# A change to a kernel

A Trainium2 kernel in raw Bass. Each change is traced through the code before it is run; then its result is given, and at the end why.

## The kernel

This version passes the check below. Parts that the changes do not touch are left out, as marked.

~~~python
import numpy as np
import concourse.bass as bass
from concourse import mybir
from contextlib import ExitStack
F32 = mybir.dt.float32
F32R = mybir.dt.float32r
BF16 = mybir.dt.bfloat16
ALU = mybir.AluOpType
ACT = mybir.ActivationFunctionType
AX = mybir.AxisListType
B, C, H, W = 8, 128, 256, 256
HW = H * W
H2, W2 = H // 2, W // 2
HW2 = H2 * W2
GRP = 4
NG = C // GRP
EPS = 1e-5
BANK = 512
TAPS = 9
BN_W = 6
V_BC1, V_BN1G, V_BN1B, V_DWB, V_GNG, V_GNB, V_PW1B, V_PW2B = range(8)
V_BC2, V_BN2G, V_BN2B, V_DWW = 8, 12, 16, 20
V_ALL = V_DWW + TAPS
K_ID = 0
K_G4 = K_ID + C
# ... lines 26 to 30 left out
K_QM = K_M48 + 48
K_ALL = K_QM + C // 16
# ... lines 33 to 35 left out
def shape_constants():
    k = np.zeros((128, K_ALL), np.float32)
    k[:, K_ID:K_ID + C] = np.eye(C)
# ... lines 39 to 41 left out
    for kh in range(4):
        k[:, K_TM + kh * 128:K_TM + (kh + 1) * 128] = p[:, None] - p[None, :] == kh - 2
    r = np.arange(96)
    m = np.arange(48)
    for kh in range(4):
        k[0:96, K_SM + kh * 48:K_SM + (kh + 1) * 48] = ((r[:, None] // 6 == m[None, :] // 3)
                                                        & (r[:, None] % 6 - m[None, :] % 3 == kh))
# ... lines 49 to 52 left out
class Chain:
    def __init__(self, engine, semaphore, base=0):
        self.engine, self.semaphore, self.base, self.n = engine, semaphore, base, 0
    def link(self, instruction):
        self.n += 1
        instruction.then_inc(self.semaphore, 1)
        self.engine.wait_ge(self.semaphore, self.base + self.n)
def build(nc, x, vec, wc1, pw1, pw2, wc2, kern, halo_k, const, out):
    z_d = nc.dram_tensor("z_scratch", (C, B, HW2), F32, kind="Internal").ap()
    u_d = nc.dram_tensor("u_scratch", (C, B, HW2), F32, kind="Internal").ap()
    y_d = nc.dram_tensor("y_scratch", (B, C, H, W), F32, kind="Internal").ap()
    with ExitStack() as keep:
        def sbk(name, shape, dt=F32):
            return keep.enter_context(nc.sbuf_tensor(name, shape, dt))
        V = sbk("vectors", [128, V_ALL])
        KR = sbk("blur_taps", [128, 16])
        neg_half = sbk("neg_half", [128, NG])
        x_gmean = sbk("x_group_mean", [128, B])
        x_cmean = sbk("x_channel_mean", [128, B])
        z_sum = sbk("z_sum", [128, B * CH1])
        z_sq = sbk("z_sq", [128, B * CH1])
        sem = lambda name: keep.enter_context(nc.semaphore(name))
        keepers = dict(sem=sem, V=V, KR=KR, neg_half=neg_half,
                       x_gmean=x_gmean, x_cmean=x_cmean, z_sum=z_sum, z_sq=z_sq)
        phase_conv1(nc, keepers, x, vec, wc1, kern, halo_k, const, z_d)
        K = sbk("constants", [128, K_ALL])
# ... lines 79 to 93 stand in the diff
RES = 20
STR = 4
AGAIN = CH1 - RES
ZP = 6
ZT = 2
LINKS1 = 5
CONV_ORDER = "aaaaraaaaaaaaarrraarraaararrarrr"
LOAD_ORDER = "sssssaaarsasraaaasrraaararssasasarrraaaraarr"
def numbered(order):
    seen = {}
    out = []
    for kind in order:
        out.append((kind, seen.get(kind, 0)))
        seen[kind] = seen.get(kind, 0) + 1
    return out
def chunk_of(kind, i):
    return AGAIN + i if kind == "a" else i
CONVS = numbered(CONV_ORDER)
CONV_AT = {item: q for q, item in enumerate(CONVS)}
COUNTS = [item for item in numbered(LOAD_ORDER) if item[0] != "r"]
COUNT_AT = {item: q for q, item in enumerate(COUNTS)}
STREAM = [item for item in numbered(LOAD_ORDER) if item[0] != "a"]
STREAM_AT = {item: q for q, item in enumerate(STREAM)}
FILLS0 = AGAIN // STR
FILLS = 2 * AGAIN // STR
def phase_conv1(nc, kp, x, vec, wc1, kern, halo_k, const, z_d):
    V = kp["V"]
    CW = ROWS1 * W
    ZW = CW // 4
    with ExitStack() as ctx:
        sb = lambda name, shape, dt=F32: ctx.enter_context(nc.sbuf_tensor(name, shape, dt))
        ps = lambda name, shape: ctx.enter_context(nc.psum_tensor(name, shape, F32))
        sem = kp["sem"]
        home = sb("x_resident", [128, RES, CW])
        flow = sb("x_stream", [128, STR, CW])
        stats = sb("x_stats", [128, CH1 * CW // BANK, BN_W])
# ... lines 130 to 135 left out
        mv = sb("x_mean_var", [128, 2])
# ... lines 137 to 141 left out
        bias = sb("z_bias", [128, 1])
        zp = [ps(f"z_psum{i}", [128, ZW]) for i in range(ZP)]
        small = ps("small1", [128, 4])
# ... lines 145 to 155 left out
        s_rs = sem("rstd_ready")
# ... lines 157 to 163 left out
        zv = z_d.rearrange("c b n -> b c n")
        block = ctx.enter_context(nc.Block())
        def wait_loaded(engine, b, kind, i, last):
            if kind == "a":
                engine.wait_ge(s_home[i], b * 16 + 16)
                return
            if last:
                at = i
                engine.wait_ge(s_flow[at % STR], (FILLS0 + (B - 1) * FILLS + at // STR + 1) * 16)
            else:
                at = STREAM_AT[(kind, i)]
                batch = b if kind == "r" else b - 1
                engine.wait_ge(s_flow[at % STR], batch * (FILLS * 16) + (FILLS0 + at // STR + 1) * 16)
        @block.sync
        def _(sp):
            for dst, src in ((g4[:], const[:, K_G4:K_G4 + C]), (V[:], vec), (w_sub, wc1), (kp["KR"][:], kern)):
                sp.dma_start(dst, src).then_inc(s_const, 16)
            def fetch(b, kind, i, slot):
                dst, done = (home[:, i, :], s_home[i]) if kind == "a" else (flow[:, slot, :], s_flow[slot])
                c0 = chunk_of(kind, i) * CW
                sp.dma_start(dst, xv[bass.ds(b, 1), :, c0:c0 + CW].rearrange("b c n -> c (b n)")).then_inc(done, 16)
            def wait_taken(b, less, kind, i):
                if kind == "s":
                    sp.wait_ge(s_stat, b * CH1 - less * CH1 + COUNT_AT[(kind, i)] + 1)
                else:
                    sp.wait_ge(s_conv, b * CH1 - less * CH1 + CONV_AT[(kind, i)] + 1)
# ... lines 190 to 194 left out
            def body(b, first):
                nxt = b + 1
                now = nxt - 1
                for kind, i in numbered(LOAD_ORDER):
                    into, less = (now, 0) if kind == "r" else (nxt, 1)
                    if kind == "a":
                        wait_taken(into, less, "a", i)
                        fetch(into, kind, i, 0)
                        continue
                    at = STREAM_AT[(kind, i)]
                    if at >= STR:
                        before = STREAM[at - STR]
                        wait_taken(into, less - (before[0] == "s"), *before)
                    elif first:
                        wait_taken(into, less, *flowing[at - STR])
                    else:
                        before = STREAM[at - STR]
                        wait_taken(into, less + (before[0] != "s"), *before)
                    fetch(into, kind, i, at % STR)
# ... lines 214 to 224 left out
        def _(pool):
            pool.memset(kp["neg_half"][:], -0.5).then_inc(s_set, 1)
            pool.wait_ge(s_set, 1)
            with pool.Fori(0, B) as b:
                pool.wait_ge(s_ve, b + 1)
                nc.gpsimd.tensor_tensor(rs[:], ve[:], kp["neg_half"][:, 0:1], ALU.pow).then_inc(s_rs, 1)
        @block.vector
        def _(dve):
            dve.wait_ge(s_const, 16 * 4)
            pair = w_sub.rearrange("p (a b) o -> p a b o", b=2)
            nc.vector.tensor_tensor(t_ab[:, 0:2, :], pair[:, :, 0, :], pair[:, :, 1, :], ALU.add).then_inc(s_prep, 1)
            nc.vector.tensor_tensor(t_ab[:, 2:4, :], pair[:, :, 0, :], pair[:, :, 1, :], ALU.subtract).then_inc(s_prep, 1)
# ... lines 237 to 239 left out
            nc.vector.tensor_tensor(wp[:, :, 0, :], tp[:, :, 0, :], tp[:, :, 1, :], ALU.add).then_inc(s_prep, 1)
            nc.vector.tensor_tensor(wp[:, :, 1, :], tp[:, :, 0, :], tp[:, :, 1, :], ALU.subtract).then_inc(s_prep, 1)
            dve.wait_ge(s_prep, 4)
            nc.vector.tensor_scalar(w_ph[:], w_ph[:], 0.5, None, ALU.mult).then_inc(s_prep, 1)
            dve.wait_ge(s_prep, 5)
            def count(b, q, prologue):
# ... lines 246 to 250 left out
                at = i if kind == "a" else STREAM_AT[(kind, i)] % STR
                at = i % STR if kind == "s" and prologue else at
                for k in range(CW // BANK):
                    piece = (home if kind == "a" else flow)[:, at, k * BANK:(k + 1) * BANK]
                    ins = nc.vector.bn_stats(stats[:, q * (CW // BANK) + k, :], piece)
                ins.then_inc(s_stat, 1)
            def fold(b):
                dve.wait_ge(s_stat, b * CH1 + CH1)
                nc.vector.memset(waiter[:], 0.0)
                nc.vector.bn_aggr(mv[:], stats[:].rearrange("p a b -> p (a b)")).then_inc(s_mv, 1)
# ... lines 261 to 266 left out
                ch.link(nc.vector.scalar_tensor_tensor(d[:], d[:], d[:], mv[:, 1:2], ALU.mult, ALU.add))
                ch.link(nc.vector.tensor_copy(negb[:], small[:, 0:1]))
                nc.vector.tensor_copy(mv[:, 1:2], d[:]).then_inc(s_mv, 1)
                dve.wait_ge(s_avg, b * 2 + 2)
                nc.vector.tensor_scalar(ve[:], small[:, 1:2], EPS, None, ALU.add).then_inc(s_ve, 1)
                dve.wait_ge(s_rs, b + 1)
                nc.vector.tensor_scalar(w_f[:], w_ph[:], rs[:], None, ALU.mult).then_inc(s_fold, 1)
                dve.wait_ge(s_bmm, b + 1)
                dve.wait_ge(s_sq, b * CH1 + ZP)
                nc.vector.tensor_scalar(bias[:], small[:, 2:3], -1.0, None, ALU.mult).then_inc(s_bias, 1)
                assert ch.n == LINKS1
            for q in range(CH1):
                count(0, q, True)
            with dve.Fori(0, B - 1) as b:
# ... lines 281 to 285 left out
        def _(pe):
            pe.wait_ge(s_const, 16 * 4)
            def body(b, last):
                pe.wait_ge(s_mv, b * 2 + 1)
                nc.tensor.matmul(small[:, 0:1], g4[:], mv[:, 0:1], start=True, stop=True).then_inc(s_avg, 1)
                pe.wait_ge(s_mv, b * 2 + 2)
                nc.tensor.matmul(small[:, 1:2], g4[:], mv[:, 1:2], start=True, stop=True).then_inc(s_avg, 1)
                pe.wait_ge(s_fold, b + 1)
                for p in range(4):
                    ins = nc.tensor.matmul(small[:, 2:3], w_f[:, p, :], negb[:], start=(p == 0), stop=(p == 3))
                ins.then_inc(s_bmm, 1)
                for q, (kind, i) in enumerate(CONVS):
                    wait_loaded(pe, b, kind, i, last)
                    pe.wait_ge(s_sq, b * CH1 + max(q, ZP - 1) + 1)
                    at = i if kind == "a" else (i if last else STREAM_AT[(kind, i)]) % STR
                    chunk = (home if kind == "a" else flow)[:, at, :]
                    px = chunk.rearrange("c (i a j e) -> c a e i j", a=2, e=2, j=W2)
                    for half in range(ZW // BANK):
                        rows = slice(half * 4, half * 4 + 4)
                        for p in range(4):
                            ins = nc.tensor.matmul(zp[q % ZP][:, half * BANK:(half + 1) * BANK],
                                                   w_f[:, p, :], px[:, p // 2, p % 2, rows, :],
                                                   start=(p == 0), stop=(p == 3))
                    ins.then_inc(s_conv, 1)
            with pe.Fori(0, B - 1) as b:
                body(b, False)
            body(B - 1, True)
        @block.scalar
        def _(act):
            act.sem_inc(s_sq, ZP)
            for i in range(ZT):
                act.sem_inc(s_zst[i], 16)
            with act.Fori(0, B) as b:
                act.wait_ge(s_bias, b + 1)
                for q, (kind, i) in enumerate(CONVS):
                    act.wait_ge(s_conv, b * CH1 + q + 1)
                    act.wait_ge(s_zst[q % ZT], b * 16 * (CH1 // ZT) + 16 * (q // ZT + 1))
                    nc.scalar.activation(zt[:, q % ZT, :], zp[q % ZP][:], ACT.Identity, bias=bias[:],
                                         accum_out=kp["z_sum"][:, bass.ds(b * CH1 + q, 1)]).then_inc(s_evac, 1)
                    act.wait_ge(s_evac, b * CH1 + q + 1)
                    nc.scalar.activation(zp[q % ZP][:], zp[q % ZP][:], ACT.Square, bias=bias[:],
                                         accum_out=kp["z_sq"][:, bass.ds(b * CH1 + q, 1)]).then_inc(s_sq, 1)
                    chunk = chunk_of(kind, i)
                    act.dma_start(zv[bass.ds(b, 1), :, chunk * ZW:(chunk + 1) * ZW].rearrange("b c n -> c (b n)"),
                                  zt[:, q % ZT, :]).then_inc(s_zst[q % ZT], 16)
            for i in range(ZT):
# ... lines 332 to 341 stand in the diff
LAG_GRAM = 3
LAG_DW = 3
LAG_TAPS = 4
LAG_LAST = 3
LAG_STATS = 5
AHEAD = 2
def phase_mix(nc, kp, pw1, pw2, const, z_d, u_d):
    K, V, n128, neg_half = kp["K"], kp["V"], kp["n128"], kp["neg_half"]
    gram = kp["gram"]
    with ExitStack() as ctx:
# ... lines 352 to 363 stand in the diff
        u_t = sb("u_tile", [128, 4, BANK])
        u_tr = sb("u_transposed", [128, 2, 4, C + 1])
# ... lines 366 to 384 stand in the diff
        s_pow = sem("pow_wanted2")
        s_rs = sem("rstd_ready2")
        s_bn1 = sem("bn1_ready")
        s_z = [sem(f"z_loaded{i}") for i in range(4)]
        s_h = sem("h_rows_ready")
        s_dw = sem("dw_psum_ready")
        s_pr = sem("tap_products_ready")
# ... lines 392 to 398 stand in the diff
        s_b1 = sem("pw1_bias_ready")
        s_p1 = sem("pw1_ready")
        s_g1 = sem("gelu1_ready")
        s_p2 = sem("pw2_ready")
        s_u = sem("u_ready")
        s_tr = sem("u_transposed_psum")
        s_ut = sem("u_transposed_sbuf")
        s_gm = sem("gram_step_done")
        s_gacc = sem("gram_added")
        s_ust = [sem(f"u_stored{i}") for i in range(4)]
# ... lines 409 to 467 stand in the diff
            lk = Chain(dve, s_lk)
            lk.link(nc.vector.memset(gram[:], 0.0))
            lk.link(nc.vector.reduce_sum(t[:, 0:1], kp["z_sum"][:], AX.X))
            lk.link(nc.vector.reduce_sum(t[:, 1:2], kp["z_sq"][:], AX.X))
            lk.link(nc.vector.tensor_scalar(t[:, 0:2], t[:, 0:2], 1.0 / N, None, ALU.mult))
            lk.link(nc.vector.tensor_tensor(t[:, 4:5], t[:, 0:1], t[:, 0:1], ALU.mult))
            lk.link(nc.vector.tensor_tensor(t[:, 4:5], t[:, 1:2], t[:, 4:5], ALU.subtract))
            nc.vector.tensor_scalar(t[:, 2:3], t[:, 4:5], EPS, None, ALU.add).then_inc(s_pow, 1)
            lk.link(nc.vector.tensor_tensor(t[:, 5:6], t[:, 0:1], V[:, V_BC1:V_BC1 + 1], ALU.add))
            lk.link(nc.vector.tensor_tensor(t[:, 6:7], V[:, V_BC1:V_BC1 + 1], t[:, 5:6], ALU.subtract))
            dve.wait_ge(s_rs, 1)
# ... lines 479 to 667 stand in the diff
XW = ROWS3 * W
XS = 4
US = 4
YS = 8
KS = 4
AHEAD3 = 2
LAG_SPLIT = 3
LAG_BLUR = 4
LAG_LOAD = AHEAD3 + 1
LAG_STORE = AHEAD3 + LAG_BLUR + 1
LAG_SEAM = LAG_STORE + 2
PADW = W + 4
QUAD = 4
NQ = NG // QUAD
LINKS_GN = 7
FIRST, SECOND, MIDDLE, DRAIN, END = range(5)
# ... lines 684 to 687 left out
def phase_tail(nc, kp, wc2, x, u_d, y_d, out):
    K, V, neg_half, gram, quarter = kp["K"], kp["V"], kp["neg_half"], kp["gram"], kp["quarter"]
    bn2_a, bn2_d, ll_sum, y_sq = kp["bn2_a"], kp["bn2_d"], kp["ll_sum"], kp["y_sq"]
    x_gmean, x_cmean, KR = kp["x_gmean"], kp["x_cmean"], kp["KR"]
    nm_b, rs_b = kp["nm_b"], kp["rs_b"]
    with ExitStack() as ctx:
        sb = lambda name, shape, dt=F32: ctx.enter_context(nc.sbuf_tensor(name, shape, dt))
        ps = lambda name, shape: ctx.enter_context(nc.psum_tensor(name, shape, F32))
        sem = kp["sem"]
# ... lines 697 to 704 left out
        u_t = sb("u_in", [128, US, UW])
# ... lines 706 to 734 left out
        small = cv[2]
        s_w = sem("conv2_weights_loaded")
# ... lines 737 to 740 left out
        s_rs = sem("rstd_ready3")
# ... lines 742 to 744 left out
        s_u = [sem(f"u_in_loaded{i}") for i in range(US)]
# ... lines 746 to 775 left out
        uv = u_d.rearrange("c b n -> b c n")
# ... lines 777 to 788 left out
        def _(sp):
# ... lines 790 to 832 left out
            def body(b, phase):
                for k in range(LAG_SEAM if phase == END else UNITS):
                    if phase <= MIDDLE:
                        load_unit(b, k)
                    if group_at(b, phase, k, LAG_LOAD) is not None:
                        load_group(b, k)
                    if group_at(b, phase, k, LAG_STORE) is not None:
                        store_group(b, k)
                    if group_at(b, phase, k, LAG_SEAM) is not None and (k - LAG_SEAM) % QUAD == QUAD - 1:
                        store_seam(b, k)
# ... lines 843 to 848 left out
        def _(pool):
# ... lines 850 to 857 left out
            def rests(b, phase, k):
                g = k - LAG_SPLIT
                h = g % 2
                at = b * NG - NG + g
# ... lines 862 to 876 left out
            def body(b, phase):
                for k in range(LAG_SPLIT if phase == END else UNITS):
                    if group_at(b, phase, k, LAG_SPLIT) is not None:
                        rests(b, phase, k)
                    if k == 1 and SECOND <= phase <= DRAIN:
                        pool.wait_ge(s_gve, b)
                        nc.gpsimd.tensor_tensor(st[:, 8:9], st[:, 7:8], neg_half[:, 0:1], ALU.pow).then_inc(s_grs, 1)
            phases(pool, body)
        @block.vector
        def _(dve):
# ... lines 887 to 906 left out
            for kw in range(4):
                for kh in range(4):
                    for to, first, cols in ((band, K_TM, 128), (sband, K_SM, 48)):
                        rows = 96 if to is sband else 128
# ... lines 911 to 942 left out
            def residual(b, k):
                i = k % XS
                dve.wait_ge(s_x[i], b * (16 * UNITS // XS) + 16 * (k // XS) + 16)
                dve.wait_ge(s_s2, b * UNITS + k + 1)
                nc.vector.scalar_tensor_tensor(x_t[:, i, :], d_t[:], 0.5, x_t[:, i, :],
                                               ALU.mult, ALU.add).then_inc(s_y, 1)
# ... lines 949 to 1103 left out
                def body(b, phase):
                    for k in range(LAG_BLUR if phase == END else UNITS):
                        if phase <= MIDDLE:
                            convolve(b, phase, k)
                        blurring = group_at(b, phase, k, LAG_BLUR) is not None
                        if blurring:
                            blur(b, k, 0, products)
                        if SECOND <= phase <= DRAIN and k == 1:
                            gn2_average(b, phase)
                        if SECOND <= phase <= DRAIN and k == 2:
                            gn2_tables(b, phase)
                        if blurring and (k - LAG_BLUR) % QUAD == QUAD - 1:
                            seam(b, phase, k, seam_products)
                        if blurring:
                            blur(b, k, 1, products)
# ... lines 1119 to 1181 left out
            def body(b, phase):
                for k in range(LAG_SPLIT if phase == END else UNITS):
                    if phase <= MIDDLE:
                        gelus(b, k)
                    if k >= 1 and phase <= MIDDLE:
                        finish(b, k - 1)
                    elif k == 0 and SECOND <= phase <= DRAIN:
                        finish(b - 1, UNITS - 1)
                    if group_at(b, phase, k, LAG_SPLIT) is not None:
                        split(b, phase, k)
                        if (k - LAG_SPLIT) % QUAD == 2:
                            split_seam(b, phase, k)
# ... lines 1194 to 1204 left out
        taps = a(L1_conv_kernel)[::-1, ::-1]
        rows = np.zeros((128, 4), np.float32)
# ... lines 1207 to 1235 left out
~~~

## The check

Each version is built for the chip and then run in the instruction-level simulator with its race detector on. The run must end, and the outputs must be finite and agree with the reference within bounds. A version can fail by a data race, a semaphore race, a deadlock, NaN or inf, wrong values, a read of memory that it has not written, or a refusal by the build. The simulator fills memory that was never written with NaN and refuses most reads of bytes that still belong to an earlier tile.

## Change 1, to the kernel above

~~~diff
--- before.py
+++ after.py
@@ -79,15 +79,15 @@
         n128 = sbk("mean_over_channels", [128, 128])
         quarter = sbk("quarter", [128, 128])
         gram = sbk("gram", [128, C + 1])
+        keepers.update(K=K, n128=n128, quarter=quarter, gram=gram)
+        phase_mix(nc, keepers, pw1, pw2, const, z_d, u_d)
         bn2_a = sbk("bn2_scale", [128, 4])
         bn2_d = sbk("bn2_shift", [128, 4])
         ll_sum = sbk("ll_sum", [128, B, 32])
         y_sq = sbk("y_sq", [128, B, 32])
         nm_b = sbk("neg_mean_all", [128, B * NG])
         rs_b = sbk("rstd_all", [128, B * NG])
-        keepers.update(K=K, n128=n128, quarter=quarter, gram=gram, bn2_a=bn2_a, bn2_d=bn2_d,
-                       ll_sum=ll_sum, y_sq=y_sq, nm_b=nm_b, rs_b=rs_b)
-        phase_mix(nc, keepers, pw1, pw2, const, z_d, u_d)
+        keepers.update(bn2_a=bn2_a, bn2_d=bn2_d, ll_sum=ll_sum, y_sq=y_sq, nm_b=nm_b, rs_b=rs_b)
         phase_tail(nc, keepers, wc2, x, u_d, y_d, out)
 ROWS1 = 8
 CH1 = H // ROWS1
@@ -332,10 +332,14 @@
                 act.wait_ge(s_zst[i], 16 + 16 * B * CH1 // ZT)
 R2 = BANK // W2
 STEPS = H2 // R2
+ALL2 = B * STEPS
 PE_TAPS = 2
 ACT_TAPS = 3
 DVE_TAPS = TAPS - PE_TAPS - ACT_TAPS
-LINKS_LN = 5
+BEHIND = 7
+LEAVE = STEPS + BEHIND
+BLOCKS = STEPS + 1 + BEHIND + 1
+O_SLOTS = STEPS + BEHIND - 3
 LAG_Z = 1
 LAG_TR = 1
 LAG_EVAC = 2
@@ -352,12 +356,12 @@
         sb = lambda name, shape, dt=F32: ctx.enter_context(nc.sbuf_tensor(name, shape, dt))
         ps = lambda name, shape: ctx.enter_context(nc.psum_tensor(name, shape, F32))
         sem = kp["sem"]
-        plane = sb("h_plane", [128, H2 + 2, W2 + 2])
-        o_buf = sb("depthwise_out", [128, STEPS, BANK])
+        plane = sb("h_ring", [128, 4 * BLOCKS + 2, W2 + 2])
+        o_buf = sb("depthwise_out", [128, O_SLOTS, BANK])
         z_in = sb("z_in", [128, 4, BANK])
         diag = sb("tap_diagonals", [128, PE_TAPS, C])
         w1 = sb("pw1_weights", [128, C])
-        w1f = sb("pw1_folded", [128, C])
+        w1f = sb("pw1_folded", [128, 2, C])
         w2 = sb("pw2_weights", [128, C])
         v_t = sb("gelu1_out", [128, 2, BANK])
         products = sb("tap_products", [128, 2, ACT_TAPS, BANK])
@@ -366,19 +370,20 @@
         bst = sb("o_stats", [128, STEPS, BN_W])
         mv = sb("o_mean_var", [128, 2])
         waiter = sb("waiter2", [128, 1])
-        t = sb("small_columns", [128, 8])
+        t = sb("small_columns", [128, 10])
         bn1_a = sb("bn1_scale", [128, 1])
         bn1_d = sb("bn1_shift", [128, 1])
-        b1 = sb("pw1_bias", [128, 1])
+        b1 = sb("pw1_bias", [128, 2])
         dw_p = [ps(f"dw_psum{i}", [128, BANK]) for i in range(2)]
-        p1_p = [ps(f"pw1_psum{i}", [128, BANK]) for i in range(2)]
+        p1_p = ps("pw1_psum", [128, BANK])
         p2_p = ps("pw2_psum", [128, BANK])
         tr_p = [ps(f"transpose_psum{i}", [128, BANK]) for i in range(2)]
         g_p = ps("gram_psum", [128, BANK])
-        small = g_p[:, 256:260]
+        small = ps("small2", [128, 4])
         s_w = sem("pw_weights_loaded")
-        s_k = sem("constants_loaded")
-        s_zero = sem("plane_zeroed")
+        s_id = sem("identity_loaded")
+        s_zero = sem("ring_edges_zeroed")
+        s_fill = sem("gap_rows_zeroed")
         s_lk = sem("vector_link2")
         s_lk_tap = sem("tap_link")
         s_lk_ln = sem("layer_norm_link")
@@ -392,7 +397,7 @@
         s_add = sem("tap_products_added")
         s_oo = sem("depthwise_complete")
         s_o = sem("o_stats_done")
-        s_lnm = sem("ln_means_wanted")
+        s_lnm = sem("ln_columns_ready")
         s_lna = sem("ln_average_ready")
         s_ln = sem("pw1_folded_ready")
         s_lnb = sem("pw1_bias_product")
@@ -409,59 +414,87 @@
         zv = z_d.rearrange("c b n -> b c n")
         uv = u_d.rearrange("c b n -> b c n")
         block = ctx.enter_context(nc.Block())
-        def tap(k, j):
+        def block_of(e):
+            return e // STEPS * (STEPS + 1) + e % STEPS
+        def tap(k, e):
             kh, kw = k // 3, k % 3
-            return plane[:, j * R2 + kh:j * R2 + kh + R2, kw:kw + W2]
-        def rows_of(j):
-            return plane[:, 1 + j * R2:1 + (j + 1) * R2, 1:1 + W2]
+            r = block_of(e) % BLOCKS * R2 + kh
+            return plane[:, r:r + R2, kw:kw + W2]
+        def rows_of(e):
+            r = 1 + block_of(e) % BLOCKS * R2
+            return plane[:, r:r + R2, 1:1 + W2]
+        def freed_by(at):
+            if at < BLOCKS:
+                return None
+            b, j = divmod(at - BLOCKS, STEPS + 1)
+            return b * STEPS + min(j, STEPS - 1)
+        def wait_rows(engine, e):
+            if e % STEPS == STEPS - 1:
+                engine.wait_ge(s_h, e + 1)
+                engine.wait_ge(s_fill, e // STEPS + 1)
+            else:
+                engine.wait_ge(s_h, e + 2)
         @block.sync
         def _(sp):
-            sp.dma_start(w1[:], pw1).then_inc(s_w, 16)
-            sp.dma_start(w2[:], pw2).then_inc(s_w, 16)
-            sp.dma_start(K[:], const).then_inc(s_k, 16)
-            def body(b, enters, leaves):
-                def load(j):
-                    sp.wait_ge(s_h, b * (STEPS + 1) + j + 1)
-                    sp.dma_start(z_in[:, j % 4, :],
-                                 zv[bass.ds(b, 1), :, j * BANK:(j + 1) * BANK].rearrange("b c n -> c (b n)")
-                                 ).then_inc(s_z[j % 4], 16)
-                def store(j):
-                    sp.wait_ge(s_u, (b - 1) * STEPS + j + 1)
-                    sp.dma_start(uv[bass.ds(b - 1, 1), :, j * BANK:(j + 1) * BANK].rearrange("b c n -> c (b n)"),
-                                 u_t[:, j % 4, :]).then_inc(s_ust[j % 4], 16)
-                for j in range(-AHEAD, STEPS):
-                    if enters and j + AHEAD < STEPS:
-                        load(j + AHEAD)
-                    if leaves and j >= 0:
-                        store(j)
-            body(0, True, False)
-            with sp.Fori(1, B) as b:
-                body(b, True, True)
-            body(B, False, True)
+            sp.dma_start(K[:, 0:C], const[:, 0:C]).then_inc(s_id, 16)
+            def load(e):
+                if e >= 4:
+                    sp.wait_ge(s_h, e - 3)
+                b, j = divmod(e, STEPS)
+                sp.dma_start(z_in[:, e % 4, :], zv[b, :, j * BANK:(j + 1) * BANK]).then_inc(s_z[e % 4], 16)
+            def store(l):
+                sp.wait_ge(s_u, l + 1)
+                b, j = divmod(l, STEPS)
+                sp.dma_start(uv[b, :, j * BANK:(j + 1) * BANK], u_t[:, l % 4, :]).then_inc(s_ust[l % 4], 16)
+            for p in range(-AHEAD, ALL2 + LEAVE):
+                if p + AHEAD < ALL2:
+                    load(p + AHEAD)
+                if p == 0:
+                    sp.dma_start(w1[:], pw1).then_inc(s_w, 16)
+                    sp.dma_start(w2[:], pw2).then_inc(s_w, 16)
+                    sp.dma_start(K[:, C:], const[:, C:]).then_inc(s_w, 16)
+                if p >= LEAVE:
+                    store(p - LEAVE)
+            sp.wait_ge(s_w, 48)
             for i in range(4):
-                sp.wait_ge(s_ust[i], 16 + 16 * B * STEPS // 4)
+                sp.wait_ge(s_ust[i], 16 * ALL2 // 4)
         @block.gpsimd
         def _(pool):
-            pool.memset(plane[:, 0:H2 + 2:H2 + 1, :], 0.0).then_inc(s_zero, 1)
-            pool.memset(plane[:, 1:H2 + 1, 0:W2 + 2:W2 + 1], 0.0).then_inc(s_zero, 1)
+            pool.memset(plane[:, 0:1, :], 0.0).then_inc(s_zero, 1)
+            pool.memset(plane[:, 1:4 * BLOCKS + 2, 0:W2 + 2:W2 + 1], 0.0).then_inc(s_zero, 1)
             pool.memset(u_tr[:, :, :, C:C + 1], 1.0).then_inc(s_zero, 1)
             pool.memset(n128[:], 1.0 / C).then_inc(s_zero, 1)
             pool.memset(kp["quarter"][:], 1.0 / GRP).then_inc(s_zero, 1)
+            def gap(b):
+                at = b * (STEPS + 1) + STEPS
+                last = freed_by(at)
+                if last is not None:
+                    pool.wait_ge(s_u, last + 1)
+                r = 1 + at % BLOCKS * R2
+                if at % BLOCKS == 0:
+                    pool.memset(plane[:, 4 * BLOCKS + 1, :], 0.0)
+                pool.memset(plane[:, r:r + R2, :], 0.0).then_inc(s_fill, 1)
             pool.wait_ge(s_pow, 1)
             nc.gpsimd.tensor_tensor(t[:, 3:4], t[:, 2:3], neg_half[:, 0:1], ALU.pow).then_inc(s_rs, 1)
-            with pool.Fori(0, B) as b:
-                for j in range(STEPS):
-                    pr = products[:, j % 2]
-                    for n in range(1, ACT_TAPS):
-                        pool.wait_ge(s_pr, (b * STEPS + j) * ACT_TAPS + n + 1)
-                        if n > 1:
-                            pool.wait_ge(s_add, (b * STEPS + j) * (ACT_TAPS - 1) + n - 1)
-                        nc.gpsimd.tensor_tensor(pr[:, 0, :], pr[:, 0, :], pr[:, n, :], ALU.add).then_inc(s_add, 1)
-                    pool.wait_ge(s_add, (b * STEPS + j + 1) * (ACT_TAPS - 1))
-                    pool.wait_ge(s_lk_tap, (b * STEPS + j + 1) * DVE_TAPS)
-                    nc.gpsimd.tensor_tensor(o_buf[:, j, :], o_buf[:, j, :], pr[:, 0, :], ALU.add).then_inc(s_oo, 1)
-                pool.wait_ge(s_pow, b + 2)
-                nc.gpsimd.tensor_tensor(t[:, 3:4], t[:, 2:3], neg_half[:, 0:1], ALU.pow).then_inc(s_rs, 1)
+            for e in range(ALL2 + 1):
+                b, j = divmod(e, STEPS)
+                if j == STEPS - 4:
+                    gap(b)
+                if j == 1 and b >= 1 or e == ALL2:
+                    pool.wait_ge(s_pow, b + 1)
+                    nc.gpsimd.tensor_tensor(t[:, 3:4], t[:, 2:3], neg_half[:, 0:1], ALU.pow).then_inc(s_rs, 1)
+                if e == ALL2:
+                    break
+                pr = products[:, e % 2]
+                for n in range(1, ACT_TAPS):
+                    pool.wait_ge(s_pr, e * ACT_TAPS + n + 1)
+                    if n > 1:
+                        pool.wait_ge(s_add, e * (ACT_TAPS - 1) + n - 1)
+                    nc.gpsimd.tensor_tensor(pr[:, 0, :], pr[:, 0, :], pr[:, n, :], ALU.add).then_inc(s_add, 1)
+                pool.wait_ge(s_add, (e + 1) * (ACT_TAPS - 1))
+                pool.wait_ge(s_lk_tap, (e + 1) * DVE_TAPS)
+                o = o_buf[:, e % O_SLOTS, :]
+                nc.gpsimd.tensor_tensor(o, o, pr[:, 0, :], ALU.add).then_inc(s_oo, 1)
         @block.vector
         def _(dve):
             N = float(B * HW2)
@@ -479,189 +512,195 @@
             lk.link(nc.vector.tensor_tensor(bn1_a[:], t[:, 3:4], V[:, V_BN1G:V_BN1G + 1], ALU.mult))
             nc.vector.scalar_tensor_tensor(bn1_d[:], t[:, 6:7], bn1_a[:], V[:, V_BN1B:V_BN1B + 1],
                                            ALU.mult, ALU.add).then_inc(s_bn1, 1)
-            dve.wait_ge(s_k, 16)
+            dve.wait_ge(s_id, 16)
             for k in range(PE_TAPS):
                 nc.vector.tensor_scalar(diag[:, k, :], K[:, K_ID:K_ID + C], V[:, V_DWW + k:V_DWW + k + 1],
                                         None, ALU.mult).then_inc(s_bn1, 1)
-            dve.wait_ge(s_w, 32)
-            for i in range(4):
-                dve.sem_inc(s_ust[i], 16)
-            def layer_norm(b):
-                ln = Chain(dve, s_lk_ln, b * LINKS_LN)
+            taps = Chain(dve, s_lk_tap)
+            def residual(l):
+                dve.wait_ge(s_p2, l + 1)
+                if l >= 4:
+                    dve.wait_ge(s_ust[l % 4], 16 * (l // 4))
+                    dve.wait_ge(s_tr, l - 3)
+                nc.vector.scalar_tensor_tensor(
+                    u_t[:, l % 4, :].rearrange("p (r c) -> p r c", c=W2),
+                    p2_p[:].rearrange("p (r c) -> p r c", c=W2), V[:, V_PW2B:V_PW2B + 1],
+                    rows_of(l), ALU.add, ALU.add).then_inc(s_u, 1)
+            def depthwise(e):
+                dve.wait_ge(s_dw, e + 1)
+                if e >= O_SLOTS:
+                    dve.wait_ge(s_p1, e - O_SLOTS + 1)
+                acc = dw_p[e % 2][:]
+                for n, k in enumerate(range(PE_TAPS, PE_TAPS + DVE_TAPS)):
+                    to = o_buf[:, e % O_SLOTS, :] if n == DVE_TAPS - 1 else acc
+                    taps.link(nc.vector.scalar_tensor_tensor(
+                        to.rearrange("p (r c) -> p r c", c=W2), tap(k, e),
+                        V[:, V_DWW + k:V_DWW + k + 1],
+                        acc.rearrange("p (r c) -> p r c", c=W2), ALU.mult, ALU.add))
+            def statistics(e):
+                dve.wait_ge(s_oo, e + 1)
+                nc.vector.bn_stats(bst[:, e % STEPS, :], o_buf[:, e % O_SLOTS, :]).then_inc(s_o, 1)
+            ln = Chain(dve, s_lk_ln)
+            def norm_columns(b):
                 dve.wait_ge(s_o, (b + 1) * STEPS)
                 nc.vector.memset(waiter[:], 0.0)
                 ln.link(nc.vector.bn_aggr(mv[:], bst[:].rearrange("p a b -> p (a b)")))
-                nc.vector.tensor_tensor(t[:, 0:1], mv[:, 0:1], V[:, V_DWB:V_DWB + 1], ALU.add).then_inc(s_lnm, 1)
-                dve.wait_ge(s_lna, b * 2 + 1)
-                dve.wait_ge(s_lnm, b * 2 + 1)
-                ln.link(nc.vector.tensor_tensor(t[:, 4:5], t[:, 0:1], small[:, 0:1], ALU.subtract))
-                ln.link(nc.vector.tensor_tensor(t[:, 5:6], V[:, V_DWB:V_DWB + 1], small[:, 0:1], ALU.subtract))
-                nc.vector.scalar_tensor_tensor(t[:, 1:2], t[:, 4:5], t[:, 4:5], mv[:, 1:2],
+                ln.link(nc.vector.tensor_tensor(t[:, 0:1], mv[:, 0:1], V[:, V_DWB:V_DWB + 1], ALU.add))
+                nc.vector.scalar_tensor_tensor(t[:, 1:2], t[:, 0:1], t[:, 0:1], mv[:, 1:2],
                                                ALU.mult, ALU.add).then_inc(s_lnm, 1)
-                dve.wait_ge(s_lna, b * 2 + 2)
-                nc.vector.tensor_scalar(t[:, 2:3], small[:, 1:2], EPS, None, ALU.add).then_inc(s_pow, 1)
+            def norm_variance(b):
+                dve.wait_ge(s_lna, b + 1)
+                ln.link(nc.vector.tensor_copy(t[:, 4:5], small[:, 0:1]))
+                ln.link(nc.vector.scalar_tensor_tensor(t[:, 5:6], t[:, 4:5], t[:, 4:5], small[:, 1:2],
+                                                       ALU.mult, ALU.subtract))
+                nc.vector.tensor_scalar(t[:, 2:3], t[:, 5:6], -1.0, EPS, ALU.mult, ALU.add).then_inc(s_pow, 1)
+                ln.link(nc.vector.tensor_tensor(t[:, 8:9], V[:, V_DWB:V_DWB + 1], t[:, 4:5], ALU.subtract))
+            def norm_fold(b):
                 dve.wait_ge(s_rs, b + 2)
                 ln.link(nc.vector.tensor_tensor(t[:, 6:7], t[:, 3:4], V[:, V_GNG:V_GNG + 1], ALU.mult))
-                ln.link(nc.vector.tensor_scalar(w1f[:], w1[:], t[:, 6:7], None, ALU.mult))
-                nc.vector.scalar_tensor_tensor(t[:, 7:8], t[:, 5:6], t[:, 6:7], V[:, V_GNB:V_GNB + 1],
+                ln.link(nc.vector.tensor_scalar(w1f[:, b % 2, :], w1[:], t[:, 6:7], None, ALU.mult))
+                nc.vector.scalar_tensor_tensor(t[:, 7:8], t[:, 8:9], t[:, 6:7], V[:, V_GNB:V_GNB + 1],
                                                ALU.mult, ALU.add).then_inc(s_ln, 1)
+            def norm_bias(b):
                 dve.wait_ge(s_lnb, b + 1)
-                nc.vector.tensor_tensor(b1[:], small[:, 2:3], V[:, V_PW1B:V_PW1B + 1], ALU.add).then_inc(s_b1, 1)
-                assert ln.n == LINKS_LN
-            def body(b, enters, leaves):
-                taps = Chain(dve, s_lk_tap, b * STEPS * DVE_TAPS)
-                def residual(j):
-                    dve.wait_ge(s_p2, (b - 1) * STEPS + j + 1)
-                    dve.wait_ge(s_ust[j % 4], (b - 1) * 16 * (STEPS // 4) + 16 * (j // 4 + 1))
-                    if j >= 4:
-                        dve.wait_ge(s_tr, (b - 1) * STEPS + j - 3)
-                    nc.vector.scalar_tensor_tensor(
-                        u_t[:, j % 4, :].rearrange("p (r c) -> p r c", c=W2),
-                        p2_p[:].rearrange("p (r c) -> p r c", c=W2), V[:, V_PW2B:V_PW2B + 1],
-                        rows_of(j), ALU.add, ALU.add).then_inc(s_u, 1)
-                def depthwise(j):
-                    dve.wait_ge(s_dw, b * STEPS + j + 1)
-                    acc = dw_p[j % 2][:]
-                    for n, k in enumerate(range(PE_TAPS, PE_TAPS + DVE_TAPS)):
-                        to = o_buf[:, j, :] if n == DVE_TAPS - 1 else acc
-                        taps.link(nc.vector.scalar_tensor_tensor(
-                            to.rearrange("p (r c) -> p r c", c=W2), tap(k, j),
-                            V[:, V_DWW + k:V_DWW + k + 1],
-                            acc.rearrange("p (r c) -> p r c", c=W2), ALU.mult, ALU.add))
-                def statistics(j):
-                    dve.wait_ge(s_oo, b * STEPS + j + 1)
-                    nc.vector.bn_stats(bst[:, j, :], o_buf[:, j, :]).then_inc(s_o, 1)
-                for j in range(STEPS + LAG_STATS):
-                    if leaves and j < STEPS:
-                        residual(j)
-                    if enters and LAG_TAPS <= j < STEPS + LAG_TAPS:
-                        depthwise(j - LAG_TAPS)
-                    if enters and j >= LAG_STATS:
-                        statistics(j - LAG_STATS)
-                if leaves:
-                    dve.wait_ge(s_gm, b * STEPS)
-                    nc.vector.tensor_tensor(gram[:], gram[:], g_p[:, 0:C + 1], ALU.add).then_inc(s_gacc, 1)
-                    dve.wait_ge(s_gacc, b)
-                if enters:
-                    layer_norm(b)
-            body(0, True, False)
-            with dve.Fori(1, B) as b:
-                body(b, True, True)
-            body(B, False, True)
+                nc.vector.tensor_tensor(b1[:, b % 2:b % 2 + 1], small[:, 2:3], V[:, V_PW1B:V_PW1B + 1],
+                                        ALU.add).then_inc(s_b1, 1)
+            def add_gram(b):
+                dve.wait_ge(s_gm, (b + 1) * STEPS)
+                nc.vector.tensor_tensor(gram[:], gram[:], g_p[:, 0:C + 1], ALU.add).then_inc(s_gacc, 1)
+                dve.wait_ge(s_gacc, b + 1)
+            dve.wait_ge(s_w, 48)
+            for p in range(LAG_TAPS, ALL2 + LEAVE + LAG_GRAM + 1):
+                l = p - LEAVE
+                b, j = divmod(p, STEPS)
+                if l >= STEPS and (l - LAG_GRAM - 1) % STEPS == STEPS - 1:
+                    add_gram((l - LAG_GRAM - 1) // STEPS)
+                if 0 <= l < ALL2:
+                    residual(l)
+                if j == LAG_STATS + 0 and 1 <= b:
+                    norm_variance(b - 1)
+                if j == LAG_STATS + 1 and 1 <= b:
+                    norm_bias(b - 1)
+                if p - LAG_TAPS < ALL2:
+                    depthwise(p - LAG_TAPS)
+                if j == LAG_STATS + 0 and 1 <= b:
+                    norm_fold(b - 1)
+                if 0 <= p - LAG_STATS < ALL2:
+                    statistics(p - LAG_STATS)
+                if j == LAG_STATS - 1 and 1 <= b:
+                    norm_columns(b - 1)
         @block.tensor
         def _(pe):
             pe.wait_ge(s_bn1, 1 + PE_TAPS)
-            pe.wait_ge(s_w, 32)
-            pe.wait_ge(s_k, 16)
             pe.wait_ge(s_zero, 5)
-            def body(b, enters, leaves):
-                c = b - 1
-                def taps_step(j):
-                    pe.wait_ge(s_h, 4 + b * (STEPS + 1) + j + 2)
-                    if j >= 2:
-                        pe.wait_ge(s_lk_tap, (b * STEPS + j - 1) * DVE_TAPS)
-                    for k in range(PE_TAPS):
-                        ins = nc.tensor.matmul(dw_p[j % 2][:], diag[:, k, :], tap(k, j),
-                                               start=(k == 0), stop=(k == PE_TAPS - 1))
-                    ins.then_inc(s_dw, 1)
-                def pw1_step(j):
-                    if j >= 2:
-                        pe.wait_ge(s_g1, c * STEPS + j - 1)
-                    nc.tensor.matmul(p1_p[j % 2][:], w1f[:], o_buf[:, j, :], start=True, stop=True).then_inc(s_p1, 1)
-                def pw2_step(j):
-                    pe.wait_ge(s_g1, c * STEPS + j + 1)
-                    if j >= 1:
-                        pe.wait_ge(s_u, c * STEPS + j)
-                    nc.tensor.matmul(p2_p[:], w2[:], v_t[:, j % 2, :], start=True, stop=True).then_inc(s_p2, 1)
-                def transpose_step(j):
-                    pe.wait_ge(s_u, c * STEPS + j + 1)
-                    if j >= 2:
-                        pe.wait_ge(s_ut, c * STEPS + j - 1)
-                    for q in range(4):
-                        ins = nc.tensor.transpose(tr_p[j % 2][:, q * C:(q + 1) * C],
-                                                  u_t[:, j % 4, q * C:(q + 1) * C], K[:, K_ID:K_ID + C])
-                    ins.then_inc(s_tr, 1)
-                def gram_step(j):
-                    pe.wait_ge(s_ut, c * STEPS + j + 1)
-                    for q in range(4):
-                        ins = nc.tensor.matmul(g_p[:, 0:C + 1], u_tr[:, j % 2, q, 0:C], u_tr[:, j % 2, q, :],
-                                               start=(j == 0 and q == 0), stop=(j == STEPS - 1 and q == 3))
-                    ins.then_inc(s_gm, 1)
-                if leaves:
-                    pe.wait_ge(s_b1, b)
-                    pw1_step(0)
-                for j in range(STEPS + LAG_DW):
-                    if leaves and j + 1 < STEPS:
-                        pw1_step(j + 1)
-                    if leaves and j < STEPS:
-                        pw2_step(j)
-                    if enters and j >= LAG_DW:
-                        taps_step(j - LAG_DW)
-                    if leaves and LAG_TR <= j < STEPS + LAG_TR:
-                        transpose_step(j - LAG_TR)
-                    if leaves and j >= LAG_GRAM:
-                        gram_step(j - LAG_GRAM)
-                if enters:
-                    pe.wait_ge(s_lnm, b * 2 + 1)
-                    nc.tensor.matmul(small[:, 0:1], n128[:], t[:, 0:1], start=True, stop=True).then_inc(s_lna, 1)
-                    pe.wait_ge(s_lnm, b * 2 + 2)
-                    nc.tensor.matmul(small[:, 1:2], n128[:], t[:, 1:2], start=True, stop=True).then_inc(s_lna, 1)
-                    pe.wait_ge(s_ln, b + 1)
+            def taps_step(e):
+                wait_rows(pe, e)
+                if e >= 2:
+                    pe.wait_ge(s_lk_tap, (e - 1) * DVE_TAPS)
+                for k in range(PE_TAPS):
+                    ins = nc.tensor.matmul(dw_p[e % 2][:], diag[:, k, :], tap(k, e),
+                                           start=(k == 0), stop=(k == PE_TAPS - 1))
+                ins.then_inc(s_dw, 1)
+            def pw2_step(l):
+                pe.wait_ge(s_g1, l + 1)
+                if l >= 1:
+                    pe.wait_ge(s_u, l)
+                nc.tensor.matmul(p2_p[:], w2[:], v_t[:, l % 2, :], start=True, stop=True).then_inc(s_p2, 1)
+            def pw1_step(l):
+                if l >= 1:
+                    pe.wait_ge(s_g1, l)
+                if l % STEPS == 0:
+                    pe.wait_ge(s_ln, l // STEPS + 1)
+                nc.tensor.matmul(p1_p[:], w1f[:, l // STEPS % 2, :], o_buf[:, l % O_SLOTS, :],
+                                 start=True, stop=True).then_inc(s_p1, 1)
+            def transpose_step(l):
+                pe.wait_ge(s_u, l + 1)
+                if l >= 2:
+                    pe.wait_ge(s_ut, l - 1)
+                for q in range(4):
+                    ins = nc.tensor.transpose(tr_p[l % 2][:, q * C:(q + 1) * C],
+                                              u_t[:, l % 4, q * C:(q + 1) * C], K[:, K_ID:K_ID + C])
+                ins.then_inc(s_tr, 1)
+            def gram_step(l):
+                j = l % STEPS
+                pe.wait_ge(s_ut, l + 1)
+                if j == 0 and l > 0:
+                    pe.wait_ge(s_gacc, l // STEPS)
+                for q in range(4):
+                    ins = nc.tensor.matmul(g_p[:, 0:C + 1], u_tr[:, l % 2, q, 0:C], u_tr[:, l % 2, q, :],
+                                           start=(j == 0 and q == 0), stop=(j == STEPS - 1 and q == 3))
+                ins.then_inc(s_gm, 1)
+            for p in range(LAG_DW, ALL2 + LEAVE + LAG_GRAM):
+                l = p - LEAVE
+                b, j = divmod(p, STEPS)
+                if p == LAG_DW + 1:
+                    pe.wait_ge(s_w, 48)
+                if 0 <= l < ALL2:
+                    pw2_step(l)
+                if 0 <= l + 1 < ALL2:
+                    pw1_step(l + 1)
+                if j == LAG_STATS and b >= 1:
+                    pe.wait_ge(s_lnm, b)
+                    nc.tensor.matmul(small[:, 0:2], n128[:], t[:, 0:2], start=True, stop=True).then_inc(s_lna, 1)
+                if j == LAG_STATS + 1 and b >= 1:
+                    pe.wait_ge(s_ln, b)
                     nc.tensor.matmul(small[:, 2:3], w1[:], t[:, 7:8], start=True, stop=True).then_inc(s_lnb, 1)
-            body(0, True, False)
-            with pe.Fori(1, B) as b:
-                body(b, True, True)
-            body(B, False, True)
+                if p - LAG_DW < ALL2:
+                    taps_step(p - LAG_DW)
+                if 0 <= l - LAG_TR < ALL2:
+                    transpose_step(l - LAG_TR)
+                if 0 <= l - LAG_GRAM:
+                    gram_step(l - LAG_GRAM)
         @block.scalar
         def _(act):
-            act.sem_inc(s_h, 4)
             act.wait_ge(s_bn1, 1)
             act.wait_ge(s_zero, 2)
-            def body(b, enters, leaves):
-                c = b - 1
-                def gelu_first(j):
-                    act.wait_ge(s_z[j % 4], b * 16 * (STEPS // 4) + 16 * (j // 4 + 1))
-                    if leaves:
-                        act.wait_ge(s_u, c * STEPS + j + 1)
-                    nc.scalar.activation(rows_of(j), z_in[:, j % 4, :].rearrange("p (r c) -> p r c", c=W2),
-                                         ACT.Gelu, scale=bn1_a[:], bias=bn1_d[:]).then_inc(s_h, 1)
-                def gelu_second(j):
-                    act.wait_ge(s_p1, c * STEPS + j + 1)
-                    if j >= 2:
-                        act.wait_ge(s_p2, c * STEPS + j - 1)
-                    nc.scalar.activation(v_t[:, j % 2, :], p1_p[j % 2][:], ACT.Gelu, bias=b1[:]).then_inc(s_g1, 1)
-                def evacuate(j):
-                    act.wait_ge(s_tr, c * STEPS + j + 1)
-                    if j >= 2:
-                        act.wait_ge(s_gm, c * STEPS + j - 1)
-                    nc.scalar.activation(u_tr[:, j % 2, :, 0:C], tr_p[j % 2][:].rearrange("p (q c) -> p q c", c=C),
-                                         ACT.Copy).then_inc(s_ut, 1)
-                def tap_last(j):
-                    act.wait_ge(s_h, 4 + b * (STEPS + 1) + j + 2)
-                    if j >= 2:
-                        act.wait_ge(s_oo, b * STEPS + j - 1)
-                    for n in range(ACT_TAPS):
-                        k = TAPS - ACT_TAPS + n
-                        nc.scalar.activation(products[:, j % 2, n, :].rearrange("p (r c) -> p r c", c=W2), tap(k, j),
-                                             ACT.Copy, scale=V[:, V_DWW + k:V_DWW + k + 1]).then_inc(s_pr, 1)
-                if leaves:
-                    act.wait_ge(s_b1, b)
-                for j in range(STEPS + LAG_LAST):
-                    if leaves and j < STEPS:
-                        gelu_second(j)
-                    if enters and LAG_Z <= j < STEPS + LAG_Z:
-                        gelu_first(j - LAG_Z)
-                        if j == STEPS:
-                            act.wait_ge(s_h, 4 + b * (STEPS + 1) + STEPS)
-                            act.sem_inc(s_h, 1)
-                    if leaves and LAG_EVAC <= j < STEPS + LAG_EVAC:
-                        evacuate(j - LAG_EVAC)
-                    if enters and j >= LAG_LAST:
-                        tap_last(j - LAG_LAST)
-            body(0, True, False)
-            with act.Fori(1, B) as b:
-                body(b, True, True)
-            body(B, False, True)
+            def gelu_first(e):
+                act.wait_ge(s_z[e % 4], 16 * (e // 4 + 1))
+                at = block_of(e)
+                last = freed_by(at)
+                if last is not None:
+                    act.wait_ge(s_u, last + 1)
+                rows = z_in[:, e % 4, :].rearrange("p (r c) -> p r c", c=W2)
+                if at % BLOCKS == BLOCKS - 1:
+                    nc.scalar.activation(plane[:, 0, 1:1 + W2], rows[:, R2 - 1, :], ACT.Gelu,
+                                         scale=bn1_a[:], bias=bn1_d[:])
+                if at % BLOCKS == 0 and at > 0:
+                    nc.scalar.activation(plane[:, 4 * BLOCKS + 1, 1:1 + W2], rows[:, 0, :], ACT.Gelu,
+                                         scale=bn1_a[:], bias=bn1_d[:])
+                nc.scalar.activation(rows_of(e), rows, ACT.Gelu, scale=bn1_a[:], bias=bn1_d[:]).then_inc(s_h, 1)
+            def gelu_second(l):
+                b = l // STEPS
+                act.wait_ge(s_p1, l + 1)
+                if l >= 2:
+                    act.wait_ge(s_p2, l - 1)
+                if l % STEPS == 0:
+                    act.wait_ge(s_b1, b + 1)
+                nc.scalar.activation(v_t[:, l % 2, :], p1_p[:], ACT.Gelu, bias=b1[:, b % 2:b % 2 + 1]).then_inc(s_g1, 1)
+            def evacuate(l):
+                act.wait_ge(s_tr, l + 1)
+                if l >= 2:
+                    act.wait_ge(s_gm, l - 1)
+                nc.scalar.activation(u_tr[:, l % 2, :, 0:C], tr_p[l % 2][:].rearrange("p (q c) -> p q c", c=C),
+                                     ACT.Copy).then_inc(s_ut, 1)
+            def tap_products(e):
+                wait_rows(act, e)
+                if e >= 2:
+                    act.wait_ge(s_oo, e - 1)
+                for n in range(ACT_TAPS):
+                    k = TAPS - ACT_TAPS + n
+                    nc.scalar.activation(products[:, e % 2, n, :].rearrange("p (r c) -> p r c", c=W2), tap(k, e),
+                                         ACT.Copy, scale=V[:, V_DWW + k:V_DWW + k + 1]).then_inc(s_pr, 1)
+            for p in range(LAG_Z, ALL2 + LEAVE + LAG_EVAC):
+                l = p - LEAVE
+                if 0 <= l < ALL2:
+                    gelu_second(l)
+                if p - LAG_Z < ALL2:
+                    gelu_first(p - LAG_Z)
+                if 0 <= l - LAG_EVAC:
+                    evacuate(l - LAG_EVAC)
+                if 0 <= p - LAG_LAST < ALL2:
+                    tap_products(p - LAG_LAST)
 ROWS3 = 8
 UNITS = H // ROWS3
 UW = ROWS3 * W // 4
~~~

### Trace

1. Hunks in order.
 - Keepers: `bn2_a`, `bn2_d`, `ll_sum`, `y_sq`, `nm_b`, `rs_b` are allocated after `phase_mix`.
 - Constants: `ALL2`, `BEHIND`, `LEAVE`, `BLOCKS`, `O_SLOTS`; `LINKS_LN` goes.
 - Buffers: `plane` becomes a ring, `o_buf` has `O_SLOTS` slots, `w1f` and `b1` double, `t` has 10 columns, `p1_p` becomes one bank, `small` gets its own bank. `s_k` becomes `s_id`; `s_fill` is new.
 - Helpers `block_of`, `freed_by`, `wait_rows`, then the sync queue, unrolled, with K loaded in two parts.
 - Pool: ring edges, `gap(b)`, unrolled tap sums, pow at `j == 1`.
 - Vector, tensor and scalar: one unrolled loop over p each, with the norm split into `norm_columns`, `norm_variance`, `norm_fold`, `norm_bias`.

2. Numbers. H2 = W2 = 128, R2 = 512/128 = 4, STEPS = 32, ALL2 = 256, LEAVE = 39, BLOCKS = 41, O_SLOTS = 36.

3. SBUF space, per partition. Ring 166·130·4 = 86320; `o_buf` 73728; `z_in` 8192; `diag` 1024; `w1`, `w1f`, `w2` 512+1024+512; `v_t` 4096; `products` 12288; `u_t` 8192; `u_tr` 4128; `bst` 768; small tensors 68. Sum: 200852. Keepers without K: 116+64+128+32+32+1024+1024+512+512+516 = 3960. K has at least 1016 columns by the visible widths (128+128+512+192+48+8), so 4064 bytes. Total: 208876. The Trainium skill's SBUF page gives about 208 KiB usable, so about 4,000 bytes remain. Lines 26 to 30 are left out and may widen K; two more 128-column tables would still leave about 2,900. Nothing printed overflows. The moved keepers (4128 bytes) are not read in `phase_mix`.

4. PSUM: dw 2, p1 1, p2 1, tr 2, g 1, small 1 = 8 banks. That fills the 8 banks exactly.

5. Ring reuse: can a slot be overwritten while read? `gelu_first(e)` waits `s_u >= last + 1`, where `last` is 41 blocks back. For e = 40, at = 41, slot 0, last = 0, so `s_u >= 1`. Residual 0 runs on vector at p = 39, long after the taps of elements 0 and 1. Across two gaps e − last is 39, so ACT at p = last + 40 waits for a residual whose `gelu_second(last)` was issued at ACT p = last + 39. No cycle.

6. Wrap rows. Block 40 (e = 39) writes row 0 with no `freed_by` wait, since at < 41. Is row 0 still read by taps of element 0? ACT has already passed `act.wait_ge(s_oo, e - 1)` for e = 36, so 35 tap sums are complete, and those follow `s_lk_tap` and `s_dw`. Ordered. Row 165 is written by e = 40, and tap 39 waits `s_h >= 41`. Gap blocks are at 32, 65, 98, 131, 164, 197, 230 and 263. Only 164 is slot 0, where `pool.memset(plane[:, 4 * BLOCKS + 1, :], 0.0)` supplies the zero row; none falls on slot 40.

7. Gap fill: for b = 1, at = 65, freed 24, wait `s_u >= 25`. Pool stands before element 60; residual 24 on vector is at p = 63 and needs sums only through 57. It can proceed. Taps 63 wait `s_fill >= 2`; the next element follows on the same engines.

8. `o_buf`: depthwise 36 reuses slot 0 after `s_p1 >= 1`. PE issues `pw1_step(0)` at p = 38, vector needs it at p = 40. `pw1_step(0)` needs `s_ln >= 1`, from vector p = 37. The single `p1_p` is guarded by `pe.wait_ge(s_g1, l)`. Closed.

9. Norm for the first batch: p = 36 is (b, j) = (1, 4), `norm_columns(0)` after `statistics(31)`, with `s_o >= 32` met. At p = 37 PE waits `s_lnm >= 1` and makes both averages; vector reads them, pow runs on Pool at e = 33 with `s_pow >= 2`, and the fold follows. At p = 38 the bias. A middle batch, c = 3, has p = 132 and needs `s_o >= 128`, met by statistics 127 in the same trip. `b1` and `w1f` slots are reused two batches later, after the residuals and `s_p1` waits that cover their readers.

10. Norm in the last trips. Batch 7: p = 260, (8, 4), `norm_columns(7)`, needs `s_o >= 256`, met by `statistics(255)` just before it. Pool's last pow at e = 256 waits `s_pow >= 9`, met. Does the condition stop there? The vector loop is `range(LAG_TAPS, ALL2 + LEAVE + LAG_GRAM + 1)` = range(4, 299). The condition is `if j == LAG_STATS - 1 and 1 <= b:`, with no upper bound on b.

11. p = 292: divmod(292, 32) = (9, 4). It holds, and 292 < 299. `norm_columns(8)` executes `dve.wait_ge(s_o, (b + 1) * STEPS)` with 9·32 = 288. The only increment of `s_o` is in `statistics`, under `0 <= p - LAG_STATS < ALL2`, 256 in all. The wait can never be met.

12. What stands behind it on the vector queue: residual 253 was issued at p = 292; residuals 254 and 255 (p = 293, 294) and `add_gram(7)` (p = 298) never run. `s_u` stays at 254, so sync stops at `store(254)`, which waits 255. PE's own loop, range(3, 298), also reaches p = 293, (9, 5), and `pe.wait_ge(s_lnm, b)` with 9, against 8 increments. Two engines therefore hold an unreachable wait.

13. Remaining places. K's identity part is waited through `s_id` and then `s_bn1`; the rest, `w1` and `w2` through `s_w >= 48`. Gram at l = 32 waits `s_gacc >= 1`, given by vector at p = 74 as PE reaches p = 74. `u_t` reuse waits `s_ust` and `s_tr`. No race appears on these.

14. Ranking. The space margin is a small open risk because part of K's width is unseen. The unreachable wait at p = 292 is certain on every schedule, and nothing earlier was found to fail. The forecast is a hang in the drain of `phase_mix`.

Verdict before the run: it deadlocks (chance of passing: 3 in 100).

### Result

The version deadlocked.

~~~text
DeadlockException: Deadlock detected!
simulate(): machine quiescent with 13 timeline(s) still parked — deadlock:
  The program has branches, so an instruction said to be still to come may never run.
  Core 0: DVE is stuck at I-9557 (Memset, kernel.py:546): o_stats_done (Sem160) is 256 and must be >= 288. Everything found on this core that adds to it has run; DVE I-9401 (BNStats, kernel.py:542) is the last in program order.
  Core 0: PE is stuck at I-14719 (Matmult, kernel.py:644): ln_columns_ready (Sem161) is 8 and must be >= 9. DVE I-9562 (TensorScalarPtr, kernel.py:549) would add 1, but comes 3 instructions after I-9557, where DVE is stuck.
  Core 0: SP is stuck at I-3183 (DMACopy, kernel.py:448): u_ready (Sem169) is 254 and must be >= 255. DVE I-9566 (TensorScalarPtr, kernel.py:525) would add 1, but comes 5 instructions after I-9557, where DVE is stuck; 1 more instruction would add to it.
  Core 0: PL is stuck at I-18351 (EventSemaphore, just before kernel.py:891): barrier_Pool_A
~~~

## Trying a fix

Steps 11 and 12 found it: DVE's `o_stats_done` at 256 wanting 288 is `norm_columns(8)`, and PE's `ln_columns_ready` at 8 wanting 9 is its counterpart. All six norm conditions lack an upper bound on `b`, so each needs `b <= B`.

~~~diff
--- before.py
+++ after.py
@@ -578,15 +578,15 @@
                 if 0 <= l < ALL2:
                     residual(l)
-                if j == LAG_STATS + 0 and 1 <= b:
+                if j == LAG_STATS + 0 and 1 <= b <= B:
                     norm_variance(b - 1)
-                if j == LAG_STATS + 1 and 1 <= b:
+                if j == LAG_STATS + 1 and 1 <= b <= B:
                     norm_bias(b - 1)
                 if p - LAG_TAPS < ALL2:
                     depthwise(p - LAG_TAPS)
-                if j == LAG_STATS + 0 and 1 <= b:
+                if j == LAG_STATS + 0 and 1 <= b <= B:
                     norm_fold(b - 1)
                 if 0 <= p - LAG_STATS < ALL2:
                     statistics(p - LAG_STATS)
-                if j == LAG_STATS - 1 and 1 <= b:
+                if j == LAG_STATS - 1 and 1 <= b <= B:
                     norm_columns(b - 1)
         @block.tensor
@@ -640,8 +640,8 @@
                 if 0 <= l + 1 < ALL2:
                     pw1_step(l + 1)
-                if j == LAG_STATS and b >= 1:
+                if j == LAG_STATS and 1 <= b <= B:
                     pe.wait_ge(s_lnm, b)
                     nc.tensor.matmul(small[:, 0:2], n128[:], t[:, 0:2], start=True, stop=True).then_inc(s_lna, 1)
-                if j == LAG_STATS + 1 and b >= 1:
+                if j == LAG_STATS + 1 and 1 <= b <= B:
                     pe.wait_ge(s_ln, b)
                     nc.tensor.matmul(small[:, 2:3], w1[:], t[:, 7:8], start=True, stop=True).then_inc(s_lnb, 1)
~~~

With `b <= B` the norm runs for batches 0 to 7 only, eight times on both queues, which matches Pool's nine powers. Vector then reaches residuals 254 and 255 and `add_gram(7)`, and sync reaches `store(255)`. The bound removes instructions and adds no wait or space. The risk left is a fault in the last trips or in `phase_tail`, which the hang hid; the printed counts there close at 255, so a pass is likely. Chance of passing: 88 in 100.

The patched version passed the check.

The pass confirms that the bound ends the hang and that the drain and `phase_tail` run in the simulator; the patched version was not run on a chip. It cures the fault and adds no order: only norm work for a batch that does not exist goes, and the ring, the unrolled loops and every real batch's norm stay. The bounds were tested together, so the run proves none of them alone. The printed code shows no other place to mend.

## Why change 1 failed

A wait with a constant target hangs when the program cannot supply that many increments. The message shows this, and the Trainium skill's page on debugging hangs lists unsatisfiable semaphore waits as a cause. Before the change `layer_norm(b)` stood under `if enters:`, and `body(B, False, True)` drained the last batch without it. A chip would hang as well (not run).

The trace in hindsight. The forecast was right. Step 11 decided it. Step 12 rightly foresaw SP at `store(254)` and PE at 9, and "against 8 increments" holds for what can run, but it is not the count of the program: 8 had run, and a ninth, in `norm_columns(8)`, stands behind the DVE wait. PE's wait was therefore unreachable only through DVE's. A further wait there was out of reach by itself: `norm_fold(8)` would want `s_rs` >= 10, and Pool adds 9 in all. The space total in step 3 rested partly on left-out lines for the width of K; the build going through settles that doubt. The ring, gap and `o_buf` closings of steps 5 to 8 are supported by the patched version, which keeps those lines.

To carry over. When per-batch loops are flattened into one pipelined loop with a drain, run each guard derived from `divmod(p, STEPS)` through the last trips on every engine, and compare each wait's target with the total increments in the program, leaving out those that stand behind a wait that cannot be met.
